# A change to a kernel

A Trainium2 kernel in raw Bass. Each change is traced through the code before it is run; then its result is given, and at the end why.

## The inputs

From the reference program:

~~~python
kernel_name = 'mk_adj_preln_d2_adj_r2_13f6dd'
~~~

The reference program's inputs, by name, type and shape:

~~~text
x: float32 [2048, 512]
adj: float32 [2048, 2048]
L0_gnn_adj_scaling_factor: float32 []
L0_gnn_weight: float32 [512, 512]
L0_gnn_wgt_alpha: float32 []
L0_gnn_act_alpha: float32 []
L0_gnn_act_alpha2: float32 []
~~~

## The kernel

This version passes the check below.

~~~python
import numpy as np
import concourse.bass as bass
from concourse import mybir
from contextlib import ExitStack
P = 128
N = 2048
D = 512
T = N // P
KD = D // P
W = N // 2
B = W // P
UNITS = 2 * T
PAIR = 2 * N
RING = 4
AHEAD = 12
ACT_LEVELS = 2 ** 4 - 1
WGT_LEVELS = 2 ** 3 - 1
SA = 256.0
SG = 256.0
SZ = 32.0
GROUPS = (0, 2, 4, 8, 12, T)
LATE_GROUPS = (0, 13, T)
LATE_SUMS = (0, 2)
MOVED = tuple(range(7, 26, 2))
ADDED = (1, 3) + MOVED
TURNED = tuple(u for u in range(UNITS) if u not in MOVED)
EPS = 1e-5
def gnn_kernel(nc, x, adj, adj_scale, weight, wgt_alpha, act_alpha, act_alpha2, out):
    f32, f16, i16 = mybir.dt.float32, mybir.dt.float16, mybir.dt.int16
    ALU, ACT, AXIS = mybir.AluOpType, mybir.ActivationFunctionType, mybir.AxisListType
    ds = bass.ds
    ctx = ExitStack()
    with ctx:
        def sb(name, cols, dt=f32):
            return ctx.enter_context(nc.sbuf_tensor(name, [P, cols], dt))
        def pb(name, cols, dt=f32):
            return ctx.enter_context(nc.psum_tensor(name, [P, cols], dt))
        def sem(name):
            return ctx.enter_context(nc.semaphore(name))
        at = sb("at", T * PAIR, f16)
        feat = sb("feat", T * D)
        featp = feat[:, :].bitcast(f16)
        small = sb("small", T * D, f16)
        a_in = sb("a_in", 4 * W)
        zp = a_in[:, :].bitcast(f16)
        split = sb("split", 2 * 2 * W, f16)
        splitf = split[:, :].bitcast(f32)
        tmp = sb("tmp", 2 * D)
        ident = sb("ident", P, f16)
        ident32 = sb("ident32", P)
        mean_of = sb("mean_of", P)
        scal_row = sb("scal_row", 4)
        scal = sb("scal", 4)
        rec = sb("rec", 4)
        cst = sb("cst", 8)
        k_act, c_sup, c_out, k_wgt = cst[:, 0:1], cst[:, 1:2], cst[:, 2:3], cst[:, 3:4]
        b_wgt = cst[:, 4:5]
        st = sb("st", 8 * 6)
        mv = sb("mv", T * 2)
        mv3 = mv[:, :].rearrange("p (t two) -> p t two", two=2)
        pause = sb("pause", 1)
        var = sb("var", 2 * T)
        inv = sb("inv", 2 * T)
        c_wgt = inv[:, 0:1]
        nt1 = sb("nt1", 2 * T)
        nt2 = sb("nt2", 2 * T)
        rowsum = sb("rowsum", UNITS)
        mask = sb("mask", T)
        rd = sb("rd", T)
        shift = sb("shift", T)
        cz = sb("cz", T)
        wstat = sb("wstat", 4)
        colp = sb("colp", UNITS * B)
        late_shift = sb("late_shift", T)
        cols = sb("cols", T)
        def late(tile, off, cols, dt):
            v = at[:, tile * PAIR + off:tile * PAIR + off + cols * (2 if dt == f32 else 1)]
            return v.bitcast(f32) if dt == f32 else v
        w_raw = late(14, 0, KD * D, f32)
        w_num = late(13, 0, KD * D, f16)
        w_int = late(13, 2048, KD * D, f16)
        acc = late(15, 0, W, f32)
        def stage(u, lo):
            return late(14, 2048 * (MOVED.index(u) % 2) + lo * W, W, f16)
        xq = [late(12, 1024 * k, 2 * D, f16) for k in range(2)]
        sq = [late(11, 1024 * k, 2 * D, f16) for k in range(2)]
        hT = [late(10, 1024 * k, 2 * D, f16) for k in range(2)]
        ps_a = pb("ps_a", 2 * D)
        ps_b = pb("ps_b", 2 * D)
        ps_p = pb("ps_p", 2 * D)
        ps_h = pb("ps_h", D)
        ps_m = pb("ps_m", D)
        BANK = [ps_a[:, 0:D], ps_a[:, D:2 * D], ps_b[:, 0:D], ps_b[:, D:2 * D], ps_h[:, :], ps_m[:, :],
                ps_p[:, 0:D], ps_p[:, D:2 * D]]
        def turn_no(u):
            if u == "acc":
                return turn_no(29) + 1
            return TURNED.index(u) + (u > 29)
        def turn_bank(u):
            k = turn_no(u)
            return ps_p if k == 0 else ps_b if k % 2 and k > 1 else ps_a
        def turn_before(u):
            k = turn_no(u)
            return k - 1 if k > 3 else 0
        hT_ps_bank = [ps_h[:, :].bitcast(f16), ps_m[:, :].bitcast(f16)]
        def sup_banks(m):
            return ps_a if m and m % 2 == 0 else ps_b
        def l0_bank(r):
            if r >= 14:
                return (ps_h, ps_m)[r - 14][:, :]
            return ps_p[:, (r % 2) * D:(r % 2 + 1) * D]
        scal_in = sem("scal_in")
        scal_ps = sem("scal_ps")
        w_in = [sem("w_in0"), sem("w_in1")]
        x_in = [sem(f"x_in{n}") for n in range(T // 2)]
        a_arr = [sem(f"a_arr{k}") for k in range(AHEAD)]
        s_pre = [sem(f"s_pre{k}") for k in range(2)]
        s_arr = [sem(f"s_arr{k}") for k in range(4)]
        x1_stored = [sem(f"x1_stored{t}") for t in range(T)]
        x1_back = [sem(f"x1_back{k}") for k in range(4)]
        out_stored = sem("out_stored")
        consts = sem("consts")
        chain = sem("chain")
        var_ready = sem("var_ready")
        sd_ready = sem("sd_ready")
        wst_ready = sem("wst_ready")
        wst_ps = sem("wst_ps")
        w_scaled = sem("w_scaled")
        w_ready = sem("w_ready")
        c_wgt_ready = sem("c_wgt_ready")
        shift_ready = sem("shift_ready")
        xn_ready = sem("xn_ready")
        hT_ps = sem("hT_ps")
        hT_ready = sem("hT_ready")
        sup_ps = sem("sup_ps")
        sup_out = sem("sup_out")
        sq_ready = sem("sq_ready")
        turned = sem("turned")
        rs_done = sem("rs_done")
        athi = sem("athi")
        zeroed = sem("zeroed")
        acc_done = sem("acc_done")
        hi_ready = sem("hi_ready")
        lo_ready = sem("lo_ready")
        at_moved = [[sem(f"at_moved{k}{lo}") for lo in range(2)] for k in range(2)]
        atlo = sem("atlo")
        prod_done = sem("prod_done")
        x1_ready = sem("x1_ready")
        gt_ready = sem("gt_ready")
        ghi = sem("ghi")
        late_ready = sem("late_ready")
        g_ready = sem("g_ready")
        sum_ready = sem("sum_ready")
        shi = sem("shi")
        slo = sem("slo")
        half_used = sem("half_used")
        z_ps = sem("z_ps")
        zhi = sem("zhi")
        z_ready = sem("z_ready")
        y_done = sem("y_done")
        y_out = sem("y_out")
        block = ctx.enter_context(nc.Block())
        x_tiles = x.rearrange("(t p) d -> p t d", p=P)
        out_tiles = out.rearrange("(t p) d -> p t d", p=P)
        feat3 = feat[:, :].rearrange("p (t d) -> p t d", d=D)
        at4 = at[:, :].rearrange("p (r two i) -> p r two i", two=2, i=N)
        def unit_in(u):
            if RING <= u < AHEAD:
                return late((9, 8, 7, 6)[(u - RING) // 2], u % 2 * 2 * W, W, f32)
            return a_in[:, (u % RING) * W:(u % RING + 1) * W]
        def before(u):
            return u - AHEAD if u < AHEAD + RING else u - RING
        def sum_in(v):
            if v == 0:
                return splitf[:, W:2 * W]
            if v == 1:
                return tmp[:, :]
            k = (v - 2) % 4
            return a_in[:, k * W:(k + 1) * W]
        def sum_arrival(v):
            return s_pre[v] if v < 2 else s_arr[(v - 2) % 4]
        def sum_arrivals(v):
            return 16 if v < 2 else 16 * ((v - 2) // 4 + 1)
        def used(v):
            return v - v // T + 1
        def part(k, lo):
            return split[:, (2 * k + lo) * W:(2 * k + lo + 1) * W]
        def at_half(r, lo, h):
            return at[:, r * PAIR + lo * N + h * W:r * PAIR + lo * N + (h + 1) * W]
        def at_block(r, lo, j):
            return at[:, ds(r * PAIR + lo * N + j * P, P)]
        def at_across(h, lo, j):
            return at4[:, B * h:B * (h + 1), lo, j * P:(j + 1) * P]
        def g_part(t, lo):
            return featp[:, ds(t * 2 * D + lo * D, D)]
        def z_part(j, lo):
            if j < B:
                return small[:, (2 * j + lo) * D:(2 * j + lo + 1) * D]
            return zp[:, (2 * (j - B) + lo) * D:(2 * (j - B) + lo + 1) * D]
        def arr_sem(u):
            return a_arr[u] if u < AHEAD else a_arr[u % RING]
        TURNS = {r: [2 * r + 4] for r in range(2, 11)}
        TURNS.update({1: [4, 5, 6], 11: [26, 27], 12: [28, 29, "acc"], 13: [30, 31]})
        ROW_SUMS = {4: [0, 1], 5: [2, 3], 6: [4, 5], 8: [6, 8], "acc": []}
        MOVES = {r: [2 * r + 5] for r in range(1, 11)}
        def wait_moved(engine, u):
            k = MOVED.index(u)
            for lo in range(2):
                engine.wait_ge(at_moved[k % 2][lo], 16 * (k // 2 + 1))
        def arrivals(u):
            return 16 if u < AHEAD else 16 * ((u - AHEAD) // RING + 2)
        @block.sync
        def _(sp):
            def load_x(n):
                sp.dma_start(feat3[:, 2 * n:2 * n + 2, :], x_tiles[:, 2 * n:2 * n + 2, :]).then_inc(x_in[n], 16)
            def rows(u):
                sp.dma_start(unit_in(u), adj[(u // 2) * P:(u // 2 + 1) * P, (u % 2) * W:(u % 2 + 1) * W])\
                  .then_inc(arr_sem(u), 16)
            def rows_again(u):
                free_slot(before(u))
                rows(u)
            def free_slot(u):
                if u in ADDED:
                    sp.wait_ge(acc_done, ADDED.index(u) + 1)
                if u in MOVED:
                    sp.wait_ge(lo_ready, MOVED.index(u) + 1)
                else:
                    sp.wait_ge(turned, turn_no(u) + 1)
                    sp.wait_ge(rs_done, TURNED.index(u) + 1)
            def move(u):
                for lo, ready in ((0, hi_ready), (1, lo_ready)):
                    sp.wait_ge(ready, MOVED.index(u) + 1)
                    if u == 13:
                        free_slot(10 + lo)
                    sp.dma_start_transpose(at_half(u // 2, lo, u % 2).rearrange("p (b i) -> p b i", i=P), stage(u, lo))\
                      .then_inc(at_moved[MOVED.index(u) % 2][lo], 16)
            def store_x1(t):
                sp.wait_ge(x1_ready, t + 1)
                sp.dma_start(out_tiles[:, t:t + 1, :], feat3[:, t:t + 1, :]).then_inc(x1_stored[t], 16)
            def sums(v):
                h, j = v // T, v % T
                sp.dma_start(sum_in(v), adj[j * P:(j + 1) * P, h * W:(h + 1) * W]).then_inc(sum_arrival(v), 16)
            for h in range(2):
                sp.dma_start(w_raw[:, 2 * h * D:2 * (h + 1) * D].rearrange("p (k d) -> p k d", d=D),
                             weight.rearrange("(k p) d -> p k d", p=P)[:, 2 * h:2 * h + 2, :]).then_inc(w_in[h], 16)
            for n in range(2):
                load_x(n)
            rows(0)
            rows(1)
            for n in range(2, T // 2):
                load_x(n)
            for u in range(2, AHEAD):
                rows(u)
            sums(0)
            sums(1)
            for u in range(AHEAD, AHEAD + 4):
                rows_again(u)
            for r in range(1, 12):
                for u in MOVES.get(r, []):
                    move(u)
                if r >= 4:
                    rows_again(2 * r + 8)
                    rows_again(2 * r + 9)
                store_x1(r - 1)
            for v in range(2, 6):
                free_slot(UNITS - 6 + v)
                sums(v)
            store_x1(11)
            store_x1(12)
            for v in range(6, UNITS):
                if v in (6, 7, 8):
                    store_x1(v + 7)
                sp.wait_ge(slo, v - 3)
                sums(v)
            sp.wait_ge(z_ps, 2 * B)
            for k in range(4):
                for t in range(4 * k, 4 * k + 4):
                    sp.wait_ge(x1_stored[t], 16)
                sp.dma_start(feat3[:, 4 * k:4 * k + 4, :], out_tiles[:, 4 * k:4 * k + 4, :]).then_inc(x1_back[k], 16)
            for t in range(T):
                sp.wait_ge(y_out, t + 1)
                sp.dma_start(out_tiles[:, t:t + 1, :], feat3[:, t:t + 1, :]).then_inc(out_stored, 16)
            sp.wait_ge(out_stored, 16 * T)
        @block.gpsimd
        def _(pool):
            nc.gpsimd.memset(scal_row[:, :], 0.0).then_inc(consts, 1)
            nc.gpsimd.memset(mean_of[:, :], 1.0 / P).then_inc(consts, 1)
            nc.gpsimd.memset(ident32[:, :], 0.0).then_inc(consts, 1)
            pool.wait_ge(consts, 3)
            nc.gpsimd.affine_select(out=ident32[:, :], in_=ident32[:, :], compare_op=ALU.not_equal, fill=1.0,
                                    base=0, pattern=[[-1, P]], channel_multiplier=1).then_inc(consts, 1)
            pool.wait_ge(consts, 4)
            nc.gpsimd.tensor_copy(ident[:, :], ident32[:, :]).then_inc(consts, 1)
            pool.wait_ge(c_wgt_ready, 1)
            nc.gpsimd.tensor_scalar(w_num[:, 0:2 * D].bitcast(i16), w_raw[:, 0:2 * D], c_wgt, b_wgt, ALU.mult, ALU.add)\
              .then_inc(w_scaled, 1)
            nc.gpsimd.memset(colp[:, :], 0.0).then_inc(zeroed, 1)
            for k, u in enumerate(ADDED):
                pool.wait_ge(arr_sem(u), arrivals(u))
                if k == 0:
                    pool.wait_ge(sq_ready, T // 2)
                    nc.gpsimd.tensor_scalar(acc, unit_in(u), 0.0, 1.0, ALU.add, ALU.mult).then_inc(acc_done, 1)
                else:
                    pool.wait_ge(acc_done, k)
                    nc.gpsimd.tensor_tensor(acc, acc, unit_in(u), ALU.add).then_inc(acc_done, 1)
        @block.scalar
        def _(act):
            act.wait_ge(consts, 1)
            for n, v in ((2, act_alpha), (1, wgt_alpha), (3, act_alpha2), (0, adj_scale)):
                act.dma_start(scal_row[0:1, n:n + 1], v.partition_broadcast(1)).then_inc(scal_in, 16)
            def root(n, a, b):
                act.wait_ge(var_ready, n)
                nc.scalar.activation(nt1[:, a:b], var[:, a:b], ACT.Sqrt).then_inc(sd_ready, 1)
            def group_root(g):
                root(g + 1, GROUPS[g] + (g > 0), GROUPS[g + 1] + 1)
            def late_sqrt(g):
                root(len(GROUPS) + g, 0 if g == 0 else T + LATE_GROUPS[g], T + LATE_GROUPS[g + 1])
            def row_sum(u):
                act.wait_ge(arr_sem(u), arrivals(u))
                act.wait_ge(turned, turn_no(u) + 1)
                if u in ADDED:
                    act.wait_ge(acc_done, ADDED.index(u) + 1)
                nc.scalar.activation(unit_in(u), unit_in(u), ACT.Copy, accum_out=rowsum[:, u:u + 1]).then_inc(rs_done, 1)
            def hi_rows(u):
                k = MOVED.index(u)
                act.wait_ge(arr_sem(u), arrivals(u))
                if k < 2:
                    act.wait_ge(w_ready, 2)
                else:
                    wait_moved(act, MOVED[k - 2])
                nc.scalar.activation(stage(u, 0), unit_in(u), ACT.Copy, scale=SA, accum_out=rowsum[:, u:u + 1])\
                  .then_inc(hi_ready, 1)
            def hi_turned(u):
                act.wait_ge(turned, turn_no(u) + 1)
                if u == 12:
                    act.wait_ge(rs_done, TURNED.index(10) + 1)
                nc.scalar.activation(at_half(u // 2, 0, u % 2), turn_bank(u)[:, :], ACT.Copy, scale=SA)\
                  .then_inc(athi, 1)
            def normalise(n):
                if 2 * n in GROUPS:
                    act.wait_ge(shift_ready, GROUPS.index(2 * n) + 1)
                if n >= 2:
                    act.wait_ge(hT_ps, n - 1)
                for t in (2 * n, 2 * n + 1):
                    last = nc.scalar.activation(xq[n % 2][:, (t % 2) * D:(t % 2 + 1) * D].bitcast(i16),
                                                feat[:, t * D:(t + 1) * D],
                                                ACT.Relu, bias=shift[:, t:t + 1], scale=inv[:, t + 1:t + 2])
                last.then_inc(xn_ready, 1)
            def scale_support(m):
                act.wait_ge(sup_ps, m + 1)
                if m >= 2:
                    act.wait_ge(sq_ready, m - 1)
                nc.scalar.activation(sq[m % 2].bitcast(i16), sup_banks(m)[:, :], ACT.Relu, scale=c_sup)\
                  .then_inc(sup_out, 1)
            def g_tile(t):
                act.wait_ge(late_ready, 1 + (t >= LATE_GROUPS[1]))
                if t >= 2:
                    act.wait_ge(g_ready, t - 1)
                else:
                    act.wait_ge(slo, 2)
                nc.scalar.activation(tmp[:, (t % 2) * D:(t % 2 + 1) * D], feat[:, t * D:(t + 1) * D], ACT.Relu,
                                     bias=late_shift[:, t:t + 1], scale=rd[:, t:t + 1]).then_inc(gt_ready, 1)
            def g_hi(t):
                act.wait_ge(x1_stored[t], 16)
                act.wait_ge(gt_ready, t + 1)
                nc.scalar.activation(g_part(t, 0), tmp[:, (t % 2) * D:(t % 2 + 1) * D], ACT.Copy).then_inc(ghi, 1)
            def sum_hi(v):
                act.wait_ge(sum_ready, v + 1)
                if v >= 2 and (v - 2) % T == T - 1:
                    act.wait_ge(z_ps, B * ((v - 2) // T + 1))
                elif v >= 2:
                    act.wait_ge(half_used, used(v - 2))
                nc.scalar.activation(part(v % 2, 0), sum_in(v), ACT.Copy).then_inc(shi, 1)
            def z_hi(t):
                act.wait_ge(z_ps, t + 1)
                nc.scalar.activation(z_part(t, 0), BANK[t % B], ACT.Copy, scale=cz[:, t:t + 1]).then_inc(zhi, 1)
            group_root(0)
            normalise(0)
            group_root(1)
            scale_support(0)
            normalise(1)
            hi_turned(0)
            group_root(2)
            normalise(2)
            hi_turned(1)
            normalise(3)
            scale_support(1)
            scale_support(2)
            group_root(3)
            scale_support(3)
            normalise(4)
            normalise(5)
            group_root(4)
            normalise(6)
            scale_support(4)
            normalise(7)
            for m in range(5, T // 2):
                scale_support(m)
            hi_turned(2)
            hi_turned(3)
            for r in range(1, 14):
                for u in TURNS[r]:
                    if u == 28:
                        wait_moved(act, MOVED[-2])
                        wait_moved(act, MOVED[-1])
                    if u != "acc":
                        hi_turned(u)
                    if u == TURNS[r][0]:
                        for w in MOVES.get(r, []):
                            hi_rows(w)
                    for w in ROW_SUMS.get(u, [u]):
                        row_sum(w)
                if r == 9:
                    sum_hi(0)
                if r == 11:
                    sum_hi(1)
            late_sqrt(0)
            g_tile(0)
            g_hi(0)
            g_tile(1)
            g_hi(1)
            late_sqrt(1)
            for v in range(2, T):
                g_tile(v)
                sum_hi(v)
                g_hi(v)
            sum_hi(T)
            for t in range(B - 1):
                z_hi(t)
            sum_hi(T + 1)
            z_hi(B - 1)
            for v in range(T + 2, UNITS):
                sum_hi(v)
            for t in range(B, T):
                z_hi(t)
        @block.vector
        def _(dve):
            count = [0]
            def link(ins, fill=None):
                ins.then_inc(chain, 1)
                count[0] += 1
                if fill:
                    fill()
                dve.wait_ge(chain, count[0])
            def rsqrt(n, s, fill=()):
                fill = list(fill) + [None] * (4 - len(fill))
                dve.wait_ge(sd_ready, n)
                link(nc.vector.reciprocal(s(inv), s(nt1)), fill[0])
                link(nc.vector.tensor_tensor(s(nt2), s(inv), s(inv), ALU.mult), fill[1])
                link(nc.vector.tensor_tensor(s(nt2), s(nt2), s(var), ALU.mult), fill[2])
                link(nc.vector.tensor_scalar(s(nt2), s(nt2), -0.5, 1.5, ALU.mult, ALU.add), fill[3])
            def stats(t):
                return st[:, 24 + 6 * (t % 4):30 + 6 * (t % 4)]
            def bn(t):
                if t % 2 == 0:
                    dve.wait_ge(x_in[t // 2], 16)
                return nc.vector.bn_stats(stats(t), feat[:, t * D:(t + 1) * D])
            def aggr(n, fill=None):
                for t in (2 * n, 2 * n + 1):
                    last = nc.vector.bn_aggr(mv[:, 2 * t:2 * t + 2], stats(t))
                link(last, fill)
            def group_var(a, b):
                nc.vector.tensor_scalar(var[:, a + 1:b + 1], mv3[:, a:b, 1], EPS, k_act, ALU.add, ALU.mult).then_inc(var_ready, 1)
            def group_scale(n):
                a, b = GROUPS[n], GROUPS[n + 1]
                c = slice(a + (1 if a else 0), b + 1)
                dve.wait_ge(sd_ready, n + 1)
                link(nc.vector.reciprocal(inv[:, c], nt1[:, c]))
                link(nc.vector.tensor_tensor(nt2[:, c], inv[:, c], var[:, c], ALU.mult))
                link(nc.vector.tensor_tensor(nt2[:, c], nt2[:, c], nt1[:, c], ALU.add))
                link(nc.vector.reciprocal(inv[:, c], nt2[:, c]))
                nc.vector.scalar_tensor_tensor(shift[:, a:b], mv3[:, a:b, 0], -1.0, inv[:, a + 1:b + 1],
                                               ALU.mult, ALU.mult).then_inc(shift_ready, 1)
            def clamp_rows(m):
                dve.wait_ge(hT_ps, m + 1)
                if m >= 2:
                    dve.wait_ge(sup_ps, m - 1)
                nc.vector.tensor_scalar(hT[m % 2], hT_ps_bank[m % 2].bitcast(i16), float(ACT_LEVELS), None, ALU.min)\
                  .then_inc(hT_ready, 1)
            def clamp_support(m):
                dve.wait_ge(sup_out, m + 1)
                nc.vector.tensor_scalar(small[:, 2 * m * D:2 * (m + 1) * D], sq[m % 2].bitcast(i16), float(ACT_LEVELS),
                                        None, ALU.min).then_inc(sq_ready, 1)
            def scale_weights(h):
                link(nc.vector.tensor_scalar(w_num[:, 2 * h * D:2 * (h + 1) * D].bitcast(i16),
                                             w_raw[:, 2 * h * D:2 * (h + 1) * D], c_wgt, b_wgt, ALU.mult, ALU.add))
            def clamp_weights(h):
                if h == 0:
                    dve.wait_ge(w_scaled, 1)
                nc.vector.tensor_scalar(w_int[:, 2 * h * D:2 * (h + 1) * D],
                                        w_num[:, 2 * h * D:2 * (h + 1) * D].bitcast(i16),
                                        float(WGT_LEVELS), float(-WGT_LEVELS), ALU.min, ALU.max).then_inc(w_ready, 1)
            def column_sum(u):
                dve.wait_ge(athi, TURNED.index(u) + 1)
                nc.vector.tensor_reduce(colp[:, u * B:(u + 1) * B],
                                        turn_bank(u)[:, :].rearrange("p (b i) -> p b i", i=P), AXIS.X, ALU.add)
            def column_sum_late(u):
                both = at4[:, u // 2, :, (u % 2) * W:(u % 2 + 1) * W].rearrange("p two (b i) -> p b two i", i=P)
                return nc.vector.tensor_reduce(colp[:, u * B:(u + 1) * B], both, AXIS.XY, ALU.add)
            def lo_turned(u):
                dve.wait_ge(athi, TURNED.index(u) + 1)
                if u == 12:
                    dve.wait_ge(acc_done, ADDED.index(11) + 1)
                    dve.wait_ge(lo_ready, MOVED.index(11) + 1)
                nc.vector.scalar_tensor_tensor(at_half(u // 2, 1, u % 2), turn_bank(u)[:, :], SA,
                                               at_half(u // 2, 0, u % 2), ALU.mult, ALU.subtract).then_inc(atlo, 1)
            def scales():
                dve.wait_ge(scal_ps, 1)
                link(nc.vector.tensor_scalar(scal[:, :], ps_m[:, 2:6], float(P), None, ALU.mult))
                nc.vector.reciprocal(rec[:, :], scal[:, :])
                nc.vector.tensor_scalar(k_act, scal[:, 2:3], scal[:, 2:3], 0.25 / ACT_LEVELS ** 2, ALU.mult, ALU.mult)
                link(nc.vector.tensor_scalar(k_wgt, scal[:, 1:2], scal[:, 1:2], 0.25 / WGT_LEVELS ** 2, ALU.mult, ALU.mult))
                nc.vector.tensor_scalar(c_sup, scal[:, 2:3], scal[:, 1:2], 1.0 / WGT_LEVELS, ALU.mult, ALU.mult)
                link(nc.vector.tensor_scalar(c_out, rec[:, 0:1], scal[:, 0:1], scal[:, 3:4], ALU.mult, ALU.mult))
                nc.vector.tensor_scalar(c_sup, c_sup, rec[:, 3:4], None, ALU.mult)
                nc.vector.tensor_scalar(c_out, c_out, 1.0 / (ACT_LEVELS * SA), None, ALU.mult)
            for k in range(KD):
                if k % 2 == 0:
                    dve.wait_ge(w_in[k // 2], 16)
                last = nc.vector.bn_stats(st[:, 6 * k:6 * k + 6], w_raw[:, k * D:(k + 1) * D])
                if k == 1:
                    scales()
            link(last)
            nc.vector.bn_aggr(wstat[:, 0:2], st[:, 0:6 * KD]).then_inc(wst_ready, 1)
            bn(0)
            dve.wait_ge(wst_ready, 1)
            dve.wait_ge(wst_ps, 1)
            link(nc.vector.tensor_tensor(wstat[:, 2:3], wstat[:, 0:1], ps_m[:, 0:1], ALU.subtract))
            nc.vector.scalar_tensor_tensor(wstat[:, 3:4], wstat[:, 2:3], wstat[:, 2:3], wstat[:, 1:2],
                                           ALU.mult, ALU.add).then_inc(wst_ready, 1)
            link(bn(1))
            aggr(0)
            dve.wait_ge(wst_ps, 2)
            nc.vector.tensor_scalar(var[:, 0:1], ps_m[:, 1:2], float(D * D) / float(D * D - 1), k_wgt, ALU.mult, ALU.mult)
            group_var(0, GROUPS[1])
            group_scale(0)
            link(nc.vector.tensor_scalar(b_wgt, ps_m[:, 0:1], c_wgt, -1.0, ALU.mult, ALU.mult))
            nc.vector.memset(pause[:, :], 0.0).then_inc(c_wgt_ready, 1)
            scale_weights(1)
            bn(2)
            clamp_weights(1)
            clamp_weights(0)
            clamp_rows(0)
            link(bn(3))
            aggr(1)
            group_var(GROUPS[1], GROUPS[2])
            bn(4)
            group_scale(1)
            bn(5)
            bn(6)
            link(bn(7))
            aggr(2)
            aggr(3)
            group_var(GROUPS[2], GROUPS[3])
            clamp_rows(1)
            group_scale(2)
            lo_turned(0)
            bn(8)
            lo_turned(1)
            clamp_rows(2)
            clamp_support(0)
            bn(9)
            clamp_rows(3)
            bn(10)
            link(bn(11))
            aggr(4)
            aggr(5)
            group_var(GROUPS[3], GROUPS[4])
            clamp_support(1)
            group_scale(3)
            clamp_support(2)
            for t in range(12, 14):
                bn(t)
            clamp_rows(4)
            bn(14)
            link(bn(15))
            aggr(6)
            aggr(7)
            group_var(GROUPS[4], GROUPS[5])
            clamp_support(3)
            group_scale(4)
            clamp_rows(5)
            clamp_support(4)
            clamp_rows(6)
            clamp_support(5)
            clamp_rows(7)
            clamp_support(6)
            clamp_support(7)
            lo_turned(2)
            lo_turned(3)
            def x1_tile(r):
                dve.wait_ge(prod_done, r + 1)
                xr = feat[:, r * D:(r + 1) * D]
                nc.vector.scalar_tensor_tensor(xr, l0_bank(r), c_out, xr, ALU.mult, ALU.add).then_inc(x1_ready, 1)
                dve.wait_ge(x1_ready, r + 1)
                link(nc.vector.bn_stats(stats(r), xr))
                nc.vector.bn_aggr(mv[:, 2 * r:2 * r + 2], stats(r))
            def turned_out(u):
                if u == "acc":
                    dve.wait_ge(turned, turn_no(u) + 1)
                    nc.vector.tensor_reduce(colp[:, MOVED[0] * B:(MOVED[0] + 1) * B],
                                            turn_bank(u)[:, :].rearrange("p (b i) -> p b i", i=P), AXIS.X, ALU.add)\
                      .then_inc(atlo, 1)
                else:
                    column_sum(u)
                    lo_turned(u)
            def lo_rows(u):
                dve.wait_ge(hi_ready, MOVED.index(u) + 1)
                nc.vector.scalar_tensor_tensor(stage(u, 1), unit_in(u), SA, stage(u, 0), ALU.mult, ALU.subtract)\
                  .then_inc(lo_ready, 1)
            dve.wait_ge(zeroed, 1)
            def late_var(g):
                a, b = LATE_GROUPS[g], LATE_GROUPS[g + 1]
                link(nc.vector.memset(pause[:, :], 0.0))
                nc.vector.tensor_scalar(var[:, T + a:T + b], mv3[:, a:b, 1], EPS, None, ALU.add).then_inc(var_ready, 1)
            def late_scale(g):
                a, b = LATE_GROUPS[g], LATE_GROUPS[g + 1]
                first = 0 if g == 0 else T + a
                rsqrt(len(GROUPS) + g, lambda t: t[:, first:T + b])
                link(nc.vector.tensor_tensor(inv[:, first:T + b], inv[:, first:T + b], nt2[:, first:T + b], ALU.mult))
                if g == 0:
                    link(nc.vector.tensor_tensor(inv[:, 0:T], inv[:, 0:T], mask[:, :], ALU.mult))
                    nc.vector.tensor_scalar(cz[:, :], inv[:, 0:T], 0.5 * SZ / (SA * SG), None, ALU.mult)
                link(nc.vector.scalar_tensor_tensor(rd[:, a:b], inv[:, T + a:T + b], SG, inv[:, a:b],
                                                    ALU.mult, ALU.mult))
                nc.vector.scalar_tensor_tensor(late_shift[:, a:b], mv3[:, a:b, 0], -1.0, rd[:, a:b],
                                               ALU.mult, ALU.mult).then_inc(late_ready, 1)
            def g_low(t):
                dve.wait_ge(ghi, t + 1)
                nc.vector.tensor_tensor(g_part(t, 1), tmp[:, (t % 2) * D:(t % 2 + 1) * D], g_part(t, 0),
                                        ALU.subtract).then_inc(g_ready, 1)
            def sum_unit(v):
                h, j = v // T, v % T
                u = sum_in(v)
                u3 = u.rearrange("p (t i) -> p t i", i=P)
                dve.wait_ge(sum_arrival(v), sum_arrivals(v))
                link(nc.vector.scalar_tensor_tensor(u3, u3, SA, at_across(h, 0, j), ALU.mult, ALU.add))
                last = nc.vector.tensor_tensor(u3, u3, at_across(h, 1, j), ALU.add)
                if j // B == h:
                    link(last)
                    diag = u[:, (j % B) * P:(j % B + 1) * P]
                    last = nc.vector.scalar_tensor_tensor(diag, ident[:, :], 2 * SA, diag, ALU.mult, ALU.add)
                last.then_inc(sum_ready, 1)
            def sum_lo(v):
                dve.wait_ge(shi, v + 1)
                nc.vector.tensor_tensor(part(v % 2, 1), sum_in(v), part(v % 2, 0), ALU.subtract).then_inc(slo, 1)
            def z_lo(t):
                dve.wait_ge(zhi, t + 1)
                nc.vector.scalar_tensor_tensor(z_part(t, 1), BANK[t % B], cz[:, t:t + 1], z_part(t, 0),
                                               ALU.mult, ALU.subtract).then_inc(z_ready, 1)
            for r in range(1, 14):
                now = TURNS[r]
                turned_out(now[0])
                x1_tile(r - 1)
                for u in now[1:]:
                    turned_out(u)
                for u in MOVES.get(r, []):
                    lo_rows(u)
                if r - 4 in LATE_SUMS:
                    column_sum_late(r - 4)
                if r == 8:
                    sum_unit(0)
                if r == 9:
                    sum_lo(0)
                if r == 10:
                    sum_unit(1)
                if r == 11:
                    sum_lo(1)
            a, b = LATE_SUMS[0] * B, (LATE_SUMS[-1] + 1) * B
            link(nc.vector.memset(pause[:, :], 0.0))
            link(nc.vector.tensor_scalar(colp[:, a:b], colp[:, a:b], 1.0 / SA, None, ALU.mult))
            nc.vector.tensor_reduce(cols[:, :], colp[:, :].rearrange("p (r t) -> p t r", t=T), AXIS.X, ALU.add)
            rs3 = rowsum[:, :].rearrange("p (t two) -> p t two", two=2)
            dve.wait_ge(rs_done, len(TURNED))
            dve.wait_ge(hi_ready, len(MOVED))
            moved_sums = rs3[:, MOVED[0] // 2:MOVED[-1] // 2 + 1, 1]
            link(nc.vector.tensor_scalar(moved_sums, moved_sums, 1.0 / SA, None, ALU.mult))
            link(nc.vector.tensor_tensor(nt2[:, 0:T], rs3[:, :, 0], rs3[:, :, 1], ALU.add))
            link(nc.vector.tensor_tensor(nt2[:, 0:T], nt2[:, 0:T], cols[:, :], ALU.add))
            link(nc.vector.tensor_scalar(nt2[:, 0:T], nt2[:, 0:T], 0.5, 1.0, ALU.mult, ALU.add))
            link(nc.vector.tensor_scalar(mask[:, :], nt2[:, 0:T], 0.0, None, ALU.is_gt))
            nc.vector.tensor_scalar(var[:, 0:T], nt2[:, 0:T], 1e-30, None, ALU.max)
            late_var(0)
            late_scale(0)
            x1_tile(13)
            g_low(0)
            sum_unit(2)
            g_low(1)
            x1_tile(14)
            sum_unit(3)
            x1_tile(15)
            late_var(1)
            late_scale(1)
            sum_lo(2)
            g_low(2)
            for v in range(3, T):
                if v + 1 < T:
                    sum_unit(v + 1)
                sum_lo(v)
                g_low(v)
            sum_unit(T)
            sum_unit(T + 1)
            sum_lo(T)
            for t in range(B - 1):
                z_lo(t)
            sum_lo(T + 1)
            z_lo(B - 1)
            sum_unit(T + 2)
            for v in range(T + 2, UNITS):
                if v + 1 < UNITS:
                    sum_unit(v + 1)
                sum_lo(v)
            for t in range(B, T):
                z_lo(t)
            for t in range(T):
                dve.wait_ge(y_done, t + 1)
                dve.wait_ge(x1_back[t // 4], 16)
                xr = feat[:, t * D:(t + 1) * D]
                nc.vector.scalar_tensor_tensor(xr, BANK[t % 2], 1.0 / (SA * SZ), xr, ALU.mult, ALU.add)\
                  .then_inc(y_out, 1)
        @block.tensor
        def _(pe):
            pe.wait_ge(consts, 5)
            pe.wait_ge(scal_in, 64)
            nc.tensor.matmul(ps_m[:, 2:6], mean_of[:, :], scal_row[:, :], start=True, stop=True).then_inc(scal_ps, 1)
            for n, col in enumerate((0, 3)):
                pe.wait_ge(wst_ready, n + 1)
                nc.tensor.matmul(ps_m[:, n:n + 1], mean_of[:, :], wstat[:, col:col + 1], start=True, stop=True)\
                  .then_inc(wst_ps, 1)
            def keep_warm(products):
                for _ in range(products):
                    nc.tensor.matmul(ps_a[:, D:D + P], mean_of[:, :], mean_of[:, :], start=True, stop=True)
            def support(m):
                pe.wait_ge(hT_ready, m + 1)
                if m == 2:
                    pe.wait_ge(atlo, 2)
                elif m:
                    pe.wait_ge(sup_out, max(m - 1, 1))
                for t in range(2):
                    for k in range(KD):
                        last = nc.tensor.matmul(sup_banks(m)[:, t * D:(t + 1) * D],
                                                hT[m % 2][:, (t * KD + k) * P:(t * KD + k + 1) * P],
                                                w_int[:, k * D:(k + 1) * D], start=(k == 0), stop=(k == KD - 1))
                last.then_inc(sup_ps, 1)
            def transpose_rows(n):
                pe.wait_ge(xn_ready, n + 1)
                if n == 1:
                    pe.wait_ge(c_wgt_ready, 1)
                if n >= 2:
                    pe.wait_ge(hT_ready, n - 1)
                for k in range(2 * KD):
                    last = nc.tensor.transpose(hT_ps_bank[n % 2][:, k * P:(k + 1) * P], xq[n % 2][:, k * P:(k + 1) * P],
                                               ident[:, :])
                last.then_inc(hT_ps, 1)
            def turn(u):
                if u == "acc":
                    pe.wait_ge(acc_done, len(ADDED))
                else:
                    pe.wait_ge(arr_sem(u), arrivals(u))
                if turn_before(u):
                    pe.wait_ge(atlo, turn_before(u))
                if u in (2, 3):
                    pe.wait_ge(sup_out, T // 2 - 3 + u)
                source = acc if u == "acc" else unit_in(u)
                for k in range(B):
                    last = nc.tensor.transpose(turn_bank(u)[:, k * P:(k + 1) * P], source[:, k * P:(k + 1) * P],
                                               ident32[:, :])
                last.then_inc(turned, 1)
            def layer0(r, js):
                if js[0] == 0:
                    if 2 <= r < 14:
                        pe.wait_ge(x1_ready, r - 1)
                    pe.wait_ge(atlo, turn_no(2 * r) + 1 if r else 2)
                if js[0] <= B <= js[-1]:
                    if 2 * r + 1 in MOVED:
                        wait_moved(pe, 2 * r + 1)
                    else:
                        pe.wait_ge(atlo, turn_no(2 * r + 1) + 1)
                for j in js:
                    if r == 0 and j % 2 == 0:
                        pe.wait_ge(sq_ready, j // 2 + 1)
                    for lo in range(2):
                        last = nc.tensor.matmul(l0_bank(r), at_block(r, lo, j), small[:, j * D:(j + 1) * D],
                                                start=(j == 0 and lo == 0), stop=(j == T - 1 and lo == 1))
                if js[-1] == T - 1:
                    last.then_inc(prod_done, 1)
            keep_warm(9)
            transpose_rows(0)
            keep_warm(2)
            pe.wait_ge(w_ready, 2)
            support(0)
            turn(0)
            turn(1)
            transpose_rows(1)
            support(1)
            transpose_rows(2)
            transpose_rows(3)
            support(2)
            support(3)
            layer0(0, [0, 1])
            layer0(0, [2, 3])
            transpose_rows(4)
            transpose_rows(5)
            support(4)
            layer0(0, [4, 5])
            support(5)
            layer0(0, [6, 7])
            transpose_rows(6)
            transpose_rows(7)
            support(6)
            support(7)
            layer0(0, [8, 9])
            turn(2)
            layer0(0, [10, 11])
            turn(3)
            layer0(0, [12, 13, 14, 15])
            for r in range(1, 14):
                now = TURNS[r]
                turn(now[0])
                layer0(r, list(range(0, 4)))
                if len(now) > 1:
                    turn(now[1])
                layer0(r, list(range(4, 10)))
                if len(now) > 2:
                    turn(now[2])
                layer0(r, list(range(10, T)))
            layer0(14, list(range(T)))
            layer0(15, list(range(T)))
            def second(h, first, k, j, v):
                pe.wait_ge(slo, v + 1)
                if h == 0:
                    pe.wait_ge(g_ready, j + 1)
                for t in (0, 1, 2, 3, 6, 7, 4, 5) if first and h == 0 else range(B):
                    if first:
                        if h == 0:
                            if t == 0:
                                pe.wait_ge(atlo, len(TURNED) + 1)
                            if t >= 4:
                                pe.wait_ge(x1_ready, (15, 16, 13, 14)[t - 4])
                        else:
                            pe.wait_ge(z_ready, t + 1)
                    for lo, g_lo in ((0, 0), (0, 1), (1, 0)):
                        last = nc.tensor.matmul(BANK[t], part(k, lo)[:, t * P:(t + 1) * P], g_part(j, g_lo),
                                                start=(first and lo + g_lo == 0), stop=False)
                last.then_inc(half_used, 1)
            def second_last(h, k, j, v):
                pe.wait_ge(slo, v + 1)
                if h == 0:
                    pe.wait_ge(g_ready, j + 1)
                for t in range(B):
                    for lo, g_lo in ((0, 0), (0, 1), (1, 0)):
                        last = nc.tensor.matmul(BANK[t], part(k, lo)[:, t * P:(t + 1) * P], g_part(j, g_lo),
                                                start=False, stop=(lo == 1))
                    last.then_inc(z_ps, 1)
            def sweep(h):
                v = T * h
                second(h, True, 0, 0, v)
                second(h, False, 1, 1, v + 1)
                with pe.Fori(1, T // 2 - 1) as c:
                    for k in range(2):
                        second(h, False, k, 2 * c + k, v + 2 * c + k)
                second(h, False, 0, T - 2, v + T - 2)
                second_last(h, 1, T - 1, v + T - 1)
            sweep(0)
            sweep(1)
            def third(c, n, first):
                t = 2 * c + n
                if first:
                    pe.wait_ge(z_ready, B + n + 1)
                else:
                    pe.wait_ge(y_out, t - 1)
                for j in range(T):
                    if first and j >= B:
                        pe.wait_ge(z_ready, j + 1)
                    for lo, z_lo in ((0, 0), (0, 1), (1, 0)):
                        last = nc.tensor.matmul(BANK[n], at_block(t, lo, j), z_part(j, z_lo),
                                                start=(j == 0 and lo + z_lo == 0), stop=(j == T - 1 and lo == 1))
                last.then_inc(y_done, 1)
            third(0, 0, True)
            third(0, 1, True)
            with pe.Fori(1, T // 2) as c:
                for n in range(2):
                    third(c, n, False)
_INS = ["x", "adj", "L0_gnn_adj_scaling_factor", "L0_gnn_weight", "L0_gnn_wgt_alpha", "L0_gnn_act_alpha",
        "L0_gnn_act_alpha2"]
def kernel(**inputs):
    import concourse.bacc as bacc
    from concourse.bass_utils import run_bass_kernel_spmd
    nc = bacc.Bacc("TRN2", target_bir_lowering=False, num_devices=1)
    arrays, args = {}, []
    for name in _INS:
        a = np.ascontiguousarray(inputs[name])
        if a.ndim == 0:
            a = a.reshape(1)
        arrays[f"in_{name}"] = a
        args.append(nc.dram_tensor(f"in_{name}", a.shape, mybir.dt.from_np(a.dtype), kind="ExternalInput").ap())
    args.append(nc.dram_tensor("out_0", (N, D), mybir.dt.float32, kind="ExternalOutput").ap())
    gnn_kernel(nc, *args)
    r = run_bass_kernel_spmd(nc, [arrays], core_ids=[0])
    return r.results[0]["out_0"]
~~~

## The check

Each version is built for the chip and then run in the instruction-level simulator with its race detector on. The run must end, and the outputs must be finite and agree with the reference within bounds. A version can fail by a data race, a semaphore race, a deadlock, NaN or inf, wrong values, a read of memory that it has not written, or a refusal by the build. The simulator fills memory that was never written with NaN and refuses most reads of bytes that still belong to an earlier tile.

## Change 1, to the kernel above

~~~diff
--- before.py
+++ after.py
@@ -203,6 +203,8 @@
         TURNS.update({1: [4, 5, 6], 11: [26, 27], 12: [28, 29, "acc"], 13: [30, 31]})
         ROW_SUMS = {4: [0, 1], 5: [2, 3], 6: [4, 5], 8: [6, 8], "acc": []}
         MOVES = {r: [2 * r + 5] for r in range(1, 11)}
+        def moved_to(u, lo):
+            return at_half(u // 2, lo, u % 2).rearrange("p (b i) -> p b i", i=P)
         def wait_moved(engine, u):
             k = MOVED.index(u)
             for lo in range(2):
@@ -227,13 +229,11 @@
                 else:
                     sp.wait_ge(turned, turn_no(u) + 1)
                     sp.wait_ge(rs_done, TURNED.index(u) + 1)
-            def move(u):
-                for lo, ready in ((0, hi_ready), (1, lo_ready)):
-                    sp.wait_ge(ready, MOVED.index(u) + 1)
-                    if u == 13:
-                        free_slot(10 + lo)
-                    sp.dma_start_transpose(at_half(u // 2, lo, u % 2).rearrange("p (b i) -> p b i", i=P), stage(u, lo))\
-                      .then_inc(at_moved[MOVED.index(u) % 2][lo], 16)
+            def move_low(u):
+                sp.wait_ge(lo_ready, MOVED.index(u) + 1)
+                if u == 13:
+                    free_slot(11)
+                sp.dma_start_transpose(moved_to(u, 1), stage(u, 1)).then_inc(at_moved[MOVED.index(u) % 2][1], 16)
             def store_x1(t):
                 sp.wait_ge(x1_ready, t + 1)
                 sp.dma_start(out_tiles[:, t:t + 1, :], feat3[:, t:t + 1, :]).then_inc(x1_stored[t], 16)
@@ -253,11 +253,12 @@
                 rows(u)
             sums(0)
             sums(1)
+            move_low(7)
             for u in range(AHEAD, AHEAD + 4):
                 rows_again(u)
             for r in range(1, 12):
-                for u in MOVES.get(r, []):
-                    move(u)
+                if 2 <= r < 11:
+                    move_low(2 * r + 5)
                 if r >= 4:
                     rows_again(2 * r + 8)
                     rows_again(2 * r + 9)
@@ -330,6 +331,12 @@
                     wait_moved(act, MOVED[k - 2])
                 nc.scalar.activation(stage(u, 0), unit_in(u), ACT.Copy, scale=SA, accum_out=rowsum[:, u:u + 1])\
                   .then_inc(hi_ready, 1)
+            def move_high(u):
+                act.wait_ge(hi_ready, MOVED.index(u) + 1)
+                if u == 13:
+                    act.wait_ge(turned, turn_no(10) + 1)
+                    act.wait_ge(rs_done, TURNED.index(10) + 1)
+                act.dma_start_transpose(moved_to(u, 0), stage(u, 0)).then_inc(at_moved[MOVED.index(u) % 2][0], 16)
             def hi_turned(u):
                 act.wait_ge(turned, turn_no(u) + 1)
                 if u == 12:
@@ -410,6 +417,9 @@
                             hi_rows(w)
                     for w in ROW_SUMS.get(u, [u]):
                         row_sum(w)
+                    if u == TURNS[r][0]:
+                        for w in MOVES.get(r, []):
+                            move_high(w)
                 if r == 9:
                     sum_hi(0)
                 if r == 11:
~~~

### Trace

1. The diff, hunk by hunk.
- Hunk 1: adds `moved_to(u, lo)`, the destination view `at_half(u // 2, lo, u % 2)` rearranged to `p b i`; the same expression as before.
- Hunk 2: `move` becomes `move_low`; SP keeps only the lo = 1 transpose (`lo_ready`, `free_slot(11)` for u = 13, `at_moved[k % 2][1]`).
- Hunk 3: `move_low(7)` is issued before the four `rows_again` of u = 12..15; the loop issues `move_low(2r + 5)` for r = 2..10.
- Hunk 4: adds `move_high` on ScalarE: waits on `hi_ready`, for u = 13 on `turned` and `rs_done`, then `act.dma_start_transpose` from `stage(u, 0)`, incrementing `at_moved[k % 2][0]`.
- Hunk 5: `move_high(w)` is called after the row sums of the first turn of round r.

2. Coverage and counts. `MOVED` = 7, 9, ..., 25, ten units; `MOVES[r]` = [2r + 5] for r = 1..10. SP moves 7, then 9..25; ScalarE moves 7..25. Each `at_moved[k % 2][lo]` still gets 16 per move from one issuer. For k >= 2, `hi_rows` calls `wait_moved(act, MOVED[k - 2])` before `hi_ready` or `lo_ready` can reach k + 1, so two DMAs on one semaphore never overlap. The targets 16 * (k // 2 + 1) stand: 16 for u = 7 and 9, 80 for u = 23 and 25.

3. Legality. The Trainium skill, "DMA: Bandwidth & Descriptors", lets SP and ACT issue the DMA transpose, for 2-byte data into SBUF. `stage` and `at` are f16 in SBUF with 128 partitions, so the new instruction is legal.

4. Does the earlier `move_low(7)` hang SP? It waits `lo_ready >= 1`, from `lo_rows(7)` at the end of VectorE's round 1. Before it stand `turned_out(4)`, `x1_tile(0)`, `turned_out(5)`, `turned_out(6)` and `hi_ready >= 1`. These need arrivals of units 0..7, all issued in `rows(0)`, `rows(1)` and `for u in range(2, AHEAD)`, ahead of the move. TensorE's `turn(4)`, `turn(5)`, `turn(6)` need `atlo` 3, 4, 5 and `layer0(1, ...)` needs `atlo` 3 and 4; none needs unit 12 or later. ScalarE's round 1 runs `hi_turned(4)`, `hi_rows(7)`, `row_sum(0)`, `row_sum(1)` (`acc_done >= 1`, from GpSimd after `sq_ready >= 8`), `move_high(7)`, `hi_turned(5)`, and so on. Nothing there waits on a later SP instruction, so the wait is met.

5. Can the delayed loads starve anything? `rows_again(12..15)` now follow `move_low(7)`. Unit 12 is first needed by `turn(12)` in round 4, unit 13 by GpSimd's sixth add and by `hi_rows(13)` in round 4. Their `free_slot(0..3)` waits are met in round 1. `store_x1(0)` follows and waits `x1_ready >= 1`. No cycle forms.

6. The waits inside `move_high`. `hi_ready >= k + 1` is ScalarE's own increment on `hi_rows`, earlier in its stream, and orders the read of `stage(u, 0)`. For u = 13 (round 4): `TURNED` = 0..6, 8, 10, 12, ..., so `turn_no(10) + 1` = 9 and `TURNED.index(10) + 1` = 9. `turn(10)` and `row_sum(10)` belong to round 3; `row_sum(10)` is the ninth row sum (0, 1, 2, 3, 4, 5, 6, 8, 10). Both are satisfiable, and `hi_turned(12)` already waited on the same `rs_done` value.

7. Destination of each high move against earlier tenants of those bytes. It writes `at` tile u // 2, elements 1024..2048.
- u = 7, 9, 11: tiles 3, 4, 5 hold no `late` view.
- u = 13: tile 6 holds unit 10 in elements 0..2048; its readers `turn(10)` and `row_sum(10)` are covered by step 6.
- u = 15: tile 7 holds unit 8 there. `row_sum(8)` gave `rs_done` = 8, below the 9 already waited for, and `turned >= 8` likewise.
- u = 17, 19: tiles 8 and 9 hold units 6 and 4; the same waits cover them, and neither is in `ADDED`.
- u = 21, 23, 25: `hT[1]`, `sq[1]`, `xq[1]`. `hi_rows(7)` follows `hi_turned(4)`, whose turn came after `support(7)` on TensorE; `row_sum(1)` waited `acc_done >= 1`, which follows `sq_ready >= 8`; `scale_support(7)` waited `sup_ps >= 8`. All readers are finished.

8. Destination of the low moves, elements 3072..4096. For u = 13 this is unit 11, and `free_slot(11)` stays (`acc_done >= 5`, `lo_ready >= 3`). For u = 15 it is unit 9, covered by the same counts, as is unit 7 at u = 17. Unit 5 at u = 19 needs `rs_done >= 6`: `rows_again(16)` runs `free_slot(12)`, which waits `rs_done >= 10`, so the dropped `free_slot(10)` on SP leaves no gap.

9. Source reuse. `lo_rows(u)` reads `stage(u, 0)` while the high move reads it: two reads. The next writer `hi_rows(u + 4)` waits both `at_moved` halves, and the low half implies `lo_rows(u)` ended. `hi_turned(28)` into tile 14 still follows `wait_moved` on 23 and 25.

10. Are the two transpose streams kept apart? Before the change all twenty transposes came from SP, one stream. Now ten come from ACT and ten from SP. The same skill page warns that transposes from SP and from ACT in flight together can silently corrupt both destinations, and that the later stream must wait for the earlier one's full completion count; seeing it issued is not enough.
- u = 7: `move_high(7)` issues after `row_sum(1)`. `move_low(7)` waits only `sp.wait_ge(lo_ready, 1)`. `lo_rows(7)` waits `hi_ready >= 1` and, through `column_sum(6)`, `athi >= 7`, which ScalarE raises after issuing `move_high(7)`. That shows issue, not completion. No line on SP or VectorE waits on `at_moved[0][0]`.
- `move_high(9)` follows `hi_rows(9)` with k = 1, which waits for the arrival of unit 9 and `w_ready` but for no move; `move_low(7)` may still be in flight.
- u = 15 (k = 4): `hi_rows` waits the moves of 11 only, so `move_low(13)` is unordered against `move_high(15)`. `lo_rows(15)` is not even ordered against the issue of `move_high(15)`.
- u = 25: the same pattern, against `move_low(23)` and `move_low(25)`.
The first wait on both halves is `wait_moved`, by consumers, after both are issued. The two streams are unordered in every round.

11. How would the check meet this? The operands of the two transposes are disjoint: sources `stage(u, 0)` and `stage(u, 1)`, destinations 1024..2048 and 3072..4096. It is a conflict over the shared crossbar, fixed in the program text whatever the schedule. Whether the build refuses it, the race detector flags it, or a simulator that copies bytes lets it through, the Trainium skill does not say.

12. Weighing. Counts, hangs, aliasing and legality of operands close in steps 2 to 9. The one open fault is step 10, a certain breach of a stated hardware rule, first at `move_high(7)` against `move_low(7)`. The missing piece is a semaphore order between two DMAs, and orders in raw Bass are what the race detector follows at run time. The forecast is a failure reported as a race; a refusal at build and a pass on disjoint bytes rank behind it.

Verdict before the run: it fails with a data race (chance of passing: 33 in 100).

### Result

The version failed with a data race.

~~~text
RaceCondition: Serialization hazard (transpose DMA then transpose DMA): the earlier instruction completes at semaphore $174 >= 16 and engine SP has only waited for $174 >= 0 when the current instruction issues; two descriptor streams (different issuing engines or SWDGE queues) may have crossbar transposes in flight at the same time. On trn2 both complete with status ok while whole source rows can land in the wrong columns of both destinations. Make that engine wait for the value the earlier instruction completes at, its full completion count: a smaller count, or waiting only until the earlier instruction has issued, is not enough.
Earlier instruction:
I-447 : ACT DmaTransposeAnt wait:S[hi_ready]>=1 out=[dt.float16@at_set+13312:[[65536, 128], [128, 8], [1, 128]]] in=[dt.float16@at_set+57344:[[65536, 128], [1, 1024]]] tile_src_rows=16 tile_src_cols=128  update:S[at_moved00]+=16
Current instruction:
I-77 :  SP DmaTransposeAnt wait:S[lo_ready]>=1 out=[dt.float16@at_set+15360:[[65536, 128], [128, 8], [1, 128]]] in=[dt.float16@at_set+58368:[[65536, 128], [1, 1024]]] tile_src_rows=16 tile_src_cols=128  update:S[at_moved01]+=16
~~~

## Trying a fix

Step 10 found this fault. I-447 is `move_high(7)` on ACT, raising `at_moved00` (semaphore $174) to 16; I-77 is `move_low(7)` on SP, issued having waited for 0 of it. The repair must order both directions, low after high and next high after low, by full counts.

~~~diff
--- before.py
+++ after.py
@@ -231,4 +231,6 @@
                     sp.wait_ge(rs_done, TURNED.index(u) + 1)
             def move_low(u):
+                k = MOVED.index(u)
+                sp.wait_ge(at_moved[k % 2][0], 16 * (k // 2 + 1))
                 sp.wait_ge(lo_ready, MOVED.index(u) + 1)
                 if u == 13:
@@ -333,4 +335,7 @@
                   .then_inc(hi_ready, 1)
             def move_high(u):
+                k = MOVED.index(u)
+                if k:
+                    act.wait_ge(at_moved[(k - 1) % 2][1], 16 * ((k - 1) // 2 + 1))
                 act.wait_ge(hi_ready, MOVED.index(u) + 1)
                 if u == 13:
~~~

The waits chain high 7, low 7, high 9, low 9 through low 25, each at the other stream's full count, up to 80. The new risk is a deadlock: round r's high move now needs round r - 1's low move. That move needs `lo_rows` and ScalarE work of round r - 1 or earlier, so no cycle appears. `hi_rows` already keeps later increments of each semaphore behind the counted ones. A hidden destination race is the remaining, smaller risk. Chance of passing: 90 in 100.

The patched version passed the check.

The run confirms that the check accepts the two streams under these waits, and that no deadlock or destination race shows in the patched version; that version was not run on a chip. The patch cures the fault. It gives up all overlap between ACT's and SP's transposes, but both issuers remain. Neither wait was tested alone. These are the only transposing DMAs in the kernel, so no other place needs mending.

## Why change 1 failed

The rule comes from the message and from the Trainium skill, "DMA: Bandwidth & Descriptors": transposes issued from SP and from ACT are separate streams, and the later one must wait for the earlier one's full completion count, disjoint bytes or not. Both say a trn2 chip could corrupt both destinations with status ok, so the harm is real. Before the change, `move(u)` issued both halves from SP, a single stream.

The trace in hindsight. Step 10 decided it: it cited the two-stream rule and named the very pair in the message. The first result settles the doubt of step 11, which step 12 had resolved by a guess: the build accepts the kernel, and the race detector flags the unordered streams although their bytes are disjoint. The further pairs at u = 9, 15 and 25 were not reported by that run, which names one pair; the patched version orders them too. Its pass also bears out the closures of steps 4 to 9 beyond the first move, though with more order between the two streams than those steps assumed.

To carry over. When transposing DMAs are issued on more than one descriptor stream (those from SP, those from ACT, the gathers with transpose of each GpSimd queue), check for every pair across two streams that the later one waits for the earlier one's full completion count; disjoint bytes or a wait that only proves issue do not suffice.
